# A change to a kernel

A Trainium2 kernel in raw Bass. Each change is traced through the code before it is run; then its result is given, and at the end why.

## The kernel

This version passes the check below. Parts that the changes do not touch are left out, as marked.

~~~python
from contextlib import ExitStack
import numpy as np
import concourse.bass as bass
from concourse import mybir
P = 128
F32 = mybir.dt.float32
F32R = mybir.dt.float32r
I32 = mybir.dt.int32
ALU = mybir.AluOpType
ACT = mybir.ActivationFunctionType
AX_X = mybir.AxisListType.X
BATCHES, TOKENS, DIM = 4, 512, 512
CTX = 256
HEADS, HDIM = 16, 32
# ... lines 15 to 17 left out
TT = TOKENS // P
TILES = BATCHES * TT
CC = DIM // P
GROUPS = HEADS * HDIM // P
GH = P // HDIM
STEPS = GROUPS * TT
ALL_STEPS = BATCHES * STEPS
ALL_GROUPS = BATCHES * GROUPS
# ... lines 26 to 28 left out
GU_SIZE, D_SIZE = SLOTS * 2 * DIM * EDIM, SLOTS * EDIM * DIM
# ... lines 30 to 35 left out
LOWEST = -3e38
PLACES = STEPS * GH
FFN_PLACE = BATCHES * PLACES + 4
QUERIES, KEYS = (-1, -1, 1, 1), (3, 5, 7, 7)
ROPE_RAW, ROPE_SUM = (1, 7), (4, 9)
# ... lines 41 to 55 stand in the diff
           low=(40, 41, 43, 44))
FIRST_LN1 = dict(LN1, stats=(22, 25, 27, 29), variance=(31,), scale=(34, 36, 37, 38), turn=(40, 41, 43, 44), copy=(40, 41, 43, 44),
                 low=(41, 42, 44, 45))
CROSS = dict(
    split_projection=(), split_y=(),
# ... lines 61 to 79 stand in the diff
def build(nc, x, ctxT, waT, wpT, wqT, wkT, bq, bk, wr, we, cosT, sinT, out):
    with ExitStack() as stack:
        def sb(name, shape, dt=F32):
            return stack.enter_context(nc.sbuf_tensor(name, shape, dt))
        def sem(name):
            return stack.enter_context(nc.semaphore(name))
        def under(name, shape, dt=F32):
            with ExitStack() as at:
                return at.enter_context(nc.sbuf_tensor(name, shape, dt))
        with ExitStack() as low:
            xnT_low = low.enter_context(nc.sbuf_tensor("xnT_low", [P, CC, TOKENS], F32R))
            wqk_high = [low.enter_context(nc.sbuf_tensor(f"wqk_high{g}", [P, CC, 2 * P], F32R)) for g in range(GROUPS)]
        acc = sb("acc", [P, TILES, DIM])
        ident = sb("ident", [P, P])
        onehot = sb("onehot", [P, 2, TILES, EXPERTS])
        weight = sb("weight", [P, 2, TILES])
        slot_i = sb("slot_i", [P, 2, TILES], I32)
        first_i = sb("first_i", [P, EXPERTS + 1], I32)
# ... lines 98 to 103 stand in the diff
            return attention.enter_context(nc.sbuf_tensor(name, shape, dt))
        cos_sb = sb("cos_sb", [P, TOKENS])
        sin_sb = sb("sin_sb", [P, TOKENS])
        xnT = under("xnT", [P, CC, TOKENS])
        xnT_high = sb("xnT_high", [P, CC, TOKENS], F32R)
        rope_a = [sb(f"rope_a{i}", [P, TOKENS]) for i in range(2)]
        rope_b = [sb(f"rope_b{i}", [P, TOKENS]) for i in range(2)]
        assert (2 + CC + 4) * TOKENS >= 2 * CC * EDIM + NF * DIM
        def stack_slot(slot):
            return [sb(f"{name}{slot}", [3 * HDIM, GH, TOKENS], F32R) for name in ("qs", "ks")]
        def group_weights(g):
            raw = under(f"wqk{g}", [P, CC, 2 * P])
# ... lines 116 to 121 stand in the diff
            wqk[g], wqk_low[g] = group_weights(g)
        v_sb = sb("v_sb", [P, TT, DIM])
        assert WEIGH_LAG == TT
        probs = [sb(f"probs{i}", [P, GH, (i + 1) * P]) for i in range(2)]
        mask = sb("mask", [P, TOKENS])
# ... lines 127 to 138 left out
        wp_high = under("wp_high", [P, TT, DIM], F32R)
        att_low = under("att_low", [P, TT, DIM], F32R)
        wv_high = sb("wv_high", [P, CC, DIM], F32R)
# ... lines 142 to 147 left out
        class Norm:
            def __init__(self, name):
# ... lines 150 to 152 left out
                self.rstd = sb(name + "_rstd", [P, TT])
                self.stats_made = sem(name + "_stats_made")
                self.var_made = sem(name + "_var_made")
                self.root_made = sem(name + "_root_made")
                self.scaled = sem(name + "_scaled")
# ... lines 158 to 163 stand in the diff
        attT = sb("attT", [P, TT, DIM])
        yT = sb("yT", [P, GROUPS, TOKENS])
        x2T_high = under("x2T_high", [P, TT, CC, P], F32R)
        xn_xT = sb("xn_xT", [P, TT, CC, P])
        silu_unused = sb("silu_unused", [P, 1])
# ... lines 169 to 178 left out
        RES = (BATCHES - 1) * TT
        def weight_pieces():
            values = [tuple(w[:, c:c + 2, :] for w in (wv_sb, wv_high, wv_low)) for c in (0, 2)]
            groups = [(wqk[g][:], wqk_high[g][:], wqk_low[g][:]) for g in range(GROUPS)]
            return [groups[0]] + values + groups[1:]
        def raw_x(t):
            return xn_xT[:, t, :, :].rearrange("p c n -> p (c n)")
        wp_sb = attT
        def logits_sb(p):
            return attT[:, 0, :] if p == BATCHES - 1 else xn[:, 0, :]
        def value_tile(b, t):
            if b == 0:
                return xn[:, t, :].rearrange("p (g n) -> p g n", g=GROUPS)
            if b == 3:
                return wqk[t // 2][:, (t % 2) * 2:(t % 2) * 2 + 2, :].rearrange("p a (g n) -> p (a g) n", n=P)
            return v_sb[:, t, :].rearrange("p (g n) -> p g n", g=GROUPS)
# ... lines 195 to 197 left out
        d_raw = sb("d_raw", [P, NF, DIM])
        gu_hi, d_hi, gu_lo, d_lo = [], [], [], []
        def weight_slot(k):
            gu_hi.append(sb(f"gu_hi{k}", [P, 2 * CC, EDIM], F32R))
            d_hi.append(sb(f"d_hi{k}", [P, NF, DIM], F32R))
            gu_lo.append(sb(f"gu_lo{k}", [P, 2 * CC, EDIM], F32R))
            d_lo.append(sb(f"d_lo{k}", [P, NF, DIM], F32R))
        weight_slot(0)
        class Path:
            def __init__(self, name, xT_bank, buffers):
                self.xT_bank = xT_bank
                self.buffers = buffers
                self.x = sb(name + "_x", [P, DIM])
# ... lines 211 to 231 left out
        y_sb = sb("y_sb", [P, DIM])
        yT_low = under("yT_low", [P, GROUPS, TOKENS], F32R)
        x2T_low = under("x2T_low", [P, TT, CC, P], F32R)
        picked = sb("picked", [P, 2, 2, DIM])
        yT_high = under("yT_high", [P, GROUPS, TOKENS], F32R)
        zero_row = sb("zero_row", [P, DIM])
# ... lines 238 to 248 left out
        before = sb("before", [P, TILES + 1, EXPERTS])
# ... lines 250 to 261 left out
        arrived = sb("arrived", [P, DIM])
        ps = stack.enter_context(nc.psum_tensor("ps", [P, 8, 512], F32))
        S_BANK, T_BANK, O_BANK, QK_BANK, X_BANK = 0, 2, 4, 5, 6
        HALVES = (slice(0, TOKENS // 2), slice(TOKENS // 2, TOKENS))
        FIRST_QK_BANKS = ((QK_BANK, O_BANK), (T_BANK, T_BANK + 1))
        FIRST_VALUE_BANKS = (T_BANK, T_BANK + 1, QK_BANK, O_BANK)
        def qk_bank(G, i):
            if i and G <= GROUPS:
                return O_BANK if G == 1 else X_BANK
            return QK_BANK
        def qk_places(G):
            if G in OWN_QUERIES:
                return OWN_QUERIES[G], OWN_KEYS[G]
            return (QUERIES, KEYS) if G % GROUPS else (FIRST_QUERIES, FIRST_KEYS)
# ... lines 276 to 284 stand in the diff
                return X_BANK + t % 2
            return X_BANK if t % 2 == (b == 1) else QK_BANK
# ... lines 287 to 292 stand in the diff
            return LAST_BANKS[t] if p == BATCHES - 1 else X_BANK + 1
        SPLIT_PLACES = tuple((BATCHES - 1) * PLACES + at for at in (51, 52, 53, 55, 65, 67))
        CONSTS, LANE_PART = 7, 4
        WARM = 13
        SHARED_PLACES = 1 + 3 * TILES
# ... lines 298 to 308 left out
        INVERSE_COLS = [slice(TOKENS - P, TOKENS)] * (TT - 1) + [slice(TOKENS - 2 * P, TOKENS - P)]
# ... lines 310 to 316 left out
        def group_start(G):
            b, g = divmod(G, GROUPS)
            return b * PLACES + (g - 1) * STEPS if g else (b - 1) * PLACES
        def units_at(place, early_at, first_at, at):
            return [(G, i) for G in range(1, ALL_GROUPS)
                    for i, when in enumerate(early_at[G] if G in early_at else at if G % GROUPS else first_at)
# ... lines 323 to 325 left out
        def tiles_at(place, start, at):
            return [t for t, when in enumerate(at) if start + when == place]
# ... lines 328 to 339 left out
        w_split = sem("w_split")
# ... lines 341 to 349 left out
        v_mm = sem("v_mm")
        v_done = sem("v_done")
        qk_mm = sem("qk_mm")
        rope_raw = sem("rope_raw")
# ... lines 354 to 378 left out
        e_nb = sem("e_nb")
        e_exp = sem("e_exp")
        e_rsum = sem("e_rsum")
        a_ready = sem("a_ready")
# ... lines 383 to 388 stand in the diff
        y_made = sem("y_made")
        y_split = sem("y_split")
        xm_mm = sem("xm_mm")
        xm_added = sem("xm_added")
# ... lines 393 to 401 left out
        hi_made = sem("hi_made")
        lo_made = sem("lo_made")
# ... lines 404 to 456 left out
        def _(sp):
            def stack_high(G, i, half=0, cols=slice(0, TOKENS), done=stacked):
                sp.wait_ge(rope_high, unit(G, i, half) + 1)
                for j in ((0, 1), (0, 2))[i]:
                    sp.dma_start(stacks[G % 2][i][j * HDIM:(j + 1) * HDIM, :, cols].bitcast(F32),
                                 rope_b[i][:, cols]).then_inc(done, 16)
            def stack_low(G, i, half=0, cols=slice(0, TOKENS), done=stacked):
                j = (2, 1)[i]
                sp.wait_ge(rope_done, unit(G, i, half) + 1)
                sp.dma_start(stacks[G % 2][i][j * HDIM:(j + 1) * HDIM, :, cols].bitcast(F32),
                             rope_a[i][:, cols]).then_inc(done, 16)
# ... lines 468 to 470 left out
            def load_x(b):
# ... lines 472 to 475 left out
                sp.dma_start(xn_xT[:].rearrange("p t c n -> p t (c n)"), x_v[b]).then_inc(x_more[b - 1], 16)
# ... lines 477 to 481 left out
            def load_projection(p):
                if p:
                    sp.wait_ge(xm_mm, p * TT)
# ... lines 485 to 491 left out
            def store_xT(p):
                sp.wait_ge(norm3.copied, p * TT + TT)
                for t in range(TT):
                    sp.dma_start(xT_v[:, p * TT + t, :, :], xn_xT[:, t, :, :]).then_inc(xT_stored, 16)
            gu_v = we[0:GU_SIZE].rearrange("(r p n) -> p r n", p=P, n=EDIM)
            d_v = we[GU_SIZE:GU_SIZE + D_SIZE].rearrange("(r n) -> r n", n=DIM)
# ... lines 498 to 506 left out
            def load_group_weights(g, i, loaded):
                col = i * DIM + g * P
# ... lines 509 to 517 left out
            sp.dma_start(wv_sb[:], wa_v[:, :, 2 * DIM:3 * DIM]).then_inc(wv_loaded, 16)
            for g in range(1, GROUPS):
                for i in range(2):
                    load_group_weights(g, i, wqk_more)
            for half, done in enumerate((stacked_first, stacked)):
                stack_high(0, 0, half, HALVES[half], done)
                stack_low(0, 0, half, HALVES[half], done)
            def load_tokens(j):
                t = j % TILES
                if j:
                    sp.wait_ge(shared.xT_done, j)
                sp.dma_start(shared.x[:].rearrange("p (c n) -> p c n", c=CC), xT_v[:, t, :, :])\
                    .then_inc(shared.x_loaded, 16)
# ... lines 531 to 536 stand in the diff
                for G, i in units_at(place, OWN_SUM, FIRST_ROPE_SUM, ROPE_SUM):
                    stack_high(G, i)
# ... lines 539 to 544 stand in the diff
                                     (wr_sb[:], wr.rearrange("(c p) n -> p c n", p=P)),
                                     (bias_sb[:, 0:1], bq), (bias_sb[:, 1:2], bk)):
                        sp.dma_start(dst, src).then_inc(w_loaded, 16)
                    load_context(0)
                b, at = divmod(place, PLACES)
# ... lines 550 to 558 left out
                if place == LOAD_ACC:
                    sp.wait_ge(qk_mm, unit(ALL_GROUPS - 1, 1) + 1)
                    sp.wait_ge(v_mm, TILES)
# ... lines 562 to 565 left out
                    load_weights(0)
                if place == FIRST_TOKENS:
                    sp.wait_ge(xT_stored, 16 * TT * (BATCHES - 2))
                    sp.wait_ge(pv_mm, (BATCHES - 1) * STEPS)
                    load_tokens(0)
# ... lines 571 to 576 stand in the diff
                        store_xT(p)
            load_residual(BATCHES - 1)
            load_tokens(1)
            sp.dma_start(acc[:, 2 * TT:RES, :], mixed_v[:, 2 * TT:RES, :]).then_inc(acc_loaded, 16)
# ... lines 581 to 599 left out
            sp.dma_start(y_d[2 * TILES * P:, :].rearrange("(a p) d -> p a d", p=P),
                         zero_row[:].unsqueeze(1).to_broadcast([P, spare, DIM])).then_inc(y_cleared, 16)
# ... lines 602 to 619 left out
            for half, cols in enumerate(HALVES):
                sp.wait_ge(last_out, half + 1)
                sp.dma_start(out_v[:, TILES - 1, cols], acc[:, TILES - 1, cols]).then_inc(stored, 16)
            sp.wait_ge(stored, 16 * (TILES + 1))
        @block.gpsimd
        def _(pool):
# ... lines 626 to 639 left out
            def first_root(half):
                tiles = slice(half * TT // 2, (half + 1) * TT // 2)
# ... lines 642 to 644 left out
            def times_sine(G, i, half=0, cols=slice(0, TOKENS)):
                low = rope_a[i][:, cols]
                pool.wait_ge(rope_raw, 2 * unit(G, i, half) + 1)
                nc.gpsimd.tensor_tensor(low, low, sin_sb[:, cols], ALU.mult).then_inc(rope_sine, 1)
            def low_of_sum(G, i, half=0, cols=slice(0, TOKENS)):
                low, high = rope_a[i][:, cols], rope_b[i][:, cols]
                pool.wait_ge(rope_high, unit(G, i, half) + 1)
                nc.gpsimd.tensor_tensor(low.bitcast(F32R), low, high, ALU.subtract).then_inc(rope_done, 1)
            def cross(place):
                for p, since, when in cross_at(place):
                    if since in when["second_variance"]:
                        root(norm2, p)
                    if since in when["third_variance"]:
# ... lines 658 to 666 left out
            for place in range(FFN_PLACE):
                for G, i in units_at(place, OWN_RAW, FIRST_ROPE_RAW, ROPE_RAW):
                    times_sine(G, i)
                for G, i in units_at(place, OWN_SUM, FIRST_ROPE_SUM, ROPE_SUM):
# ... lines 671 to 730 left out
        def _(act):
            def copy_turned(norm, k, t, dst, bank, done):
                act.wait_ge(norm.turned, k * TT + t + 1)
                nc.scalar.copy(dst, ps[:, bank, :].rearrange("p (c n) -> p c n", c=CC)).then_inc(done, 1)
            def copy_first_turned(b, t):
                dst = xnT_high if b else xnT
                copy_turned(norm1, b, t, dst[:, :, t * P:(t + 1) * P], first_bank(b, t), norm1.copied)
            pieces = weight_pieces()
            def weight_high(k):
                raw, high, low = pieces[k]
                nc.scalar.copy(high, raw).then_inc(w_high, 1)
# ... lines 742 to 748 left out
            def copy_probsT(n, h):
# ... lines 750 to 753 left out
                nc.scalar.copy(probsT[n % 2][:, h, 0:w], ps[:, T_BANK + h % 2, 0:w]).then_inc(pT_done, 1)
            def copy_inverse(n):
# ... lines 756 to 759 left out
                nc.scalar.copy(inverseT[:, G % 2, i * P:(i + 1) * P], ps[:, T_BANK, INVERSE_COLS[i]])\
                    .then_inc(inverse_done, 1)
            def copy_values(b, t, bank):
                act.wait_ge(v_mm, b * TT + t + 1)
                if b == 2:
                    act.wait_ge(pv_mm, b * STEPS)
                nc.scalar.copy(value_tile(b, t), ps[:, bank, :].rearrange("p (g n) -> p g n", g=GROUPS)).then_inc(v_done, 1)
            def cross(place):
                for p, since, when in cross_at(place):
                    for i in tiles_at(since, 0, when["context_copy"]):
# ... lines 770 to 772 left out
                    for t in tiles_at(since, 0, when["energy_exp"]):
# ... lines 774 to 781 left out
                    for c in tiles_at(since, 0, when["split_projection"]):
                        act.wait_ge(wp_loaded, 16 * BATCHES)
                        act.wait_ge(v_mm, TILES)
                        nc.scalar.copy(wp_high[:, c, :], wp_sb[:, c, :]).then_inc(wp_made, 1)
                    for g in tiles_at(since, 0, when["split_y"]):
                        act.wait_ge(pv_mm, ALL_STEPS)
                        act.wait_ge(yT_done, p * GROUPS + g + 1)
                        nc.scalar.copy(yT_high[:, g, :], yT[:, g, :]).then_inc(y_made, 1)
# ... lines 790 to 807 stand in the diff
                        act.wait_ge(r_mm, p + 1)
                        if p < BATCHES - 1:
                            act.wait_ge(xn3_stored, 16 * (p + 1))
                        nc.scalar.copy(logits_sb(p), ps[:, X_BANK, :]).then_inc(r_copied, 1)
                    if since in when["route_exp"]:
                        act.wait_ge(r_shift, p + 1)
                        nc.scalar.activation(r_sc[:], r_t[:], ACT.Exp).then_inc(r_exp, 1)
            def high_part(n, buf, i):
                src, dst = weight_chunks(gu_raw, d_raw)[i], weight_chunks(gu_hi[buf], d_hi[buf])[i]
                nc.scalar.copy(dst, src).then_inc(hi_made, 1)
            def attend(place):
# ... lines 819 to 830 left out
                for b in range(BATCHES):
                    for t in tiles_at(place, b * PLACES, value_places(b)[1]):
                        copy_values(b, t, QK_BANK if b else FIRST_VALUE_BANKS[t])
                for b in range(1, BATCHES):
                    for t in tiles_at(place, (b - 1) * PLACES, first_norm_places(b)["copy"]):
# ... lines 836 to 848 left out
            def turn(path, j):
# ... lines 850 to 856 left out
                nc.scalar.copy(path.xT_hi[buf][:], source.rearrange("p (c n) -> p c n", c=CC)).then_inc(path.xT_hi_done, 1)
# ... lines 858 to 860 left out
            def hidden_high(path, j):
                act.wait_ge(path.hT_mm, j + 1)
                nc.scalar.copy(h_hi[:], ps[:, HT_BANK, 0:NF * P].rearrange("p (f n) -> p f n", f=NF))\
                    .then_inc(path.h_hi_done, 1)
            def put_routed(j):
                act.wait_ge(routed.y_mm, j + 1)
                act.wait_ge(y_stored, j * 16 + 16)
                nc.scalar.copy(y_sb[:], ps[:, Y_BANK, :]).then_inc(routed.y_out, 1)
            def stack_first_keys(half, done):
                cols = HALVES[half]
                act.wait_ge(rope_high, unit(0, 1, half) + 1)
                for j in (0, 2):
                    act.dma_start(stacks[0][1][j * HDIM:(j + 1) * HDIM, :, cols].bitcast(F32), rope_b[1][:, cols])\
                        .then_inc(done, 16)
                act.wait_ge(rope_done, unit(0, 1, half) + 1)
                act.dma_start(stacks[0][1][HDIM:2 * HDIM, :, cols].bitcast(F32), rope_a[1][:, cols]).then_inc(done, 16)
            for t in range(TT):
                copy_first_turned(0, t)
            for half, done in enumerate((stacked_first, stacked)):
                stack_first_keys(half, done)
# ... lines 881 to 932 left out
            for f in range(NF):
                nc.scalar.copy(h_hi[:, f, :], ps[:, LAST_HT_BANKS[f], 0:P]).then_inc(last_high, 1)
        @block.tensor
        def _(pe):
# ... lines 937 to 940 left out
            def turn_tile(norm, k, t, bank):
                pe.wait_ge(norm.scaled, k * TT + t + 1)
                for c in range(CC):
                    part = xn_xT[:, t, c, :] if norm is norm1 else xn[:, t, c * P:(c + 1) * P]
                    last = nc.tensor.transpose(ps[:, bank, c * P:(c + 1) * P], part, ident[:])
                last.then_inc(norm.turned, 1)
            def turn_first(b, t):
                if t < 2:
                    if b == 1 or t == 1:
                        pe.wait_ge(rope_raw, 2 * unit(GROUPS * b - 1, t if b == 1 else 1) + 2)
                    else:
                        pe.wait_ge(aT_done, (b - 2) * TT + 3)
# ... lines 953 to 955 left out
            def turn_second(p, t):
                if p < BATCHES - 1:
                    if t == 0:
                        pe.wait_ge(aT_done, p * TT + TT)
                    else:
                        pe.wait_ge(norm2.copied, p * TT + t)
                else:
                    pe.wait_ge(aT_done, p * TT + t + 1)
                turn_tile(norm2, p, t, second_bank(p, t))
            def turn_third(p, t):
                if t < 2:
                    pe.wait_ge(xm_added, p * TT + t + 3)
                elif p < BATCHES - 1:
                    pe.wait_ge(norm3.copied, p * TT + t - 1)
                else:
                    pe.wait_ge(norm2.copied, p * TT + t + 1)
                turn_tile(norm3, p, t, turn_bank(p, t))
            def project_qk(G, i, chunks, bank, cols=slice(0, TOKENS)):
                b, g = divmod(G, GROUPS)
                if 0 in chunks and G:
                    if i:
                        before = (G - 1, 1) if bank == X_BANK else (0, 1) if bank == O_BANK else (G, 0)
                        pe.wait_ge(rope_raw, 2 * unit(*before) + 2)
                    elif g == 0:
# ... lines 980 to 989 stand in the diff
                    pe.wait_ge(w_split, WEIGHTS_SPLIT[g])
                at = slice(i * P, (i + 1) * P)
                high, low = wqk_high[g], wqk_low[g]
                products = ((high, xnT_high), (high, xnT_low), (low, xnT_high)) if b else ((wqk[g], xnT),)
                for c in chunks:
                    for k, (w, xT) in enumerate(products):
                        last = nc.tensor.matmul(ps[:, bank, cols], w[:, c, at], xT[:, c, cols],
                                                start=(c == 0 and k == 0), stop=(c == CC - 1 and k == len(products) - 1))
                if CC - 1 in chunks:
                    last.then_inc(qk_mm, 1)
            def values(b, t, chunks, bank=QK_BANK):
                if 0 in chunks:
                    if b == 0:
# ... lines 1003 to 1018 stand in the diff
                        v = nc.tensor.matmul(ps[:, bank, :], xT[:, c, t * P:(t + 1) * P], w[:, c, :],
                                             start=(c == 0 and k == 0), stop=(c == CC - 1 and k == len(products) - 1))
                if CC - 1 in chunks:
                    v.then_inc(v_mm, 1)
# ... lines 1023 to 1034 left out
            def turn_probs(n, h):
                pe.wait_ge(exp_done, GH * n + h + 1)
                if n == 0 and h < 2:
                    pe.wait_ge(v_done, h + 1)
# ... lines 1039 to 1052 left out
            def weigh(n):
                G, i = divmod(n, TT)
                b, g = divmod(G, GROUPS)
# ... lines 1056 to 1058 left out
                if g == 0:
                    pe.wait_ge(v_done, b * TT + i + 1)
# ... lines 1061 to 1068 left out
            def project_out(p, t, g):
# ... lines 1070 to 1076 left out
                if p < BATCHES - 1:
                    pe.wait_ge(yT_done, p * GROUPS + g + 1)
                    products = ((yT, wp_sb),)
                else:
                    pe.wait_ge(wp_split, g + 1)
                    pe.wait_ge(y_split, g + 1)
                    products = ((yT_high, wp_high), (yT_low, wp_high), (yT_high, wp_low))
                for k, (y, w) in enumerate(products):
                    out_mm = nc.tensor.matmul(ps[:, X_BANK + t % 2, :], y[:, g, t * P:(t + 1) * P], w[:, g, :],
                                              start=(g == 0 and k == 0), stop=(g == GROUPS - 1 and k == len(products) - 1))
                if g == 0:
                    out_mm.then_inc(proj_first, 1)
                if g == GROUPS - 1:
                    out_mm.then_inc(proj_mm, 1)
            def project_context(p, i):
                if i == 0:
                    if p == 0:
                        pe.wait_ge(w_loaded, 16 * W_LOADS)
                        pe.wait_ge(norm1.copied, 2 * TT)
                    else:
                        pe.wait_ge(norm3.copied, p * TT)
                    pe.wait_ge(ctx_loaded, p * 16 + 16)
                elif p:
# ... lines 1100 to 1112 left out
            def turn_attention(p, t):
# ... lines 1114 to 1116 left out
                elif p < BATCHES - 1:
                    pe.wait_ge(aT_done, p * TT + t - 1)
                for c in range(TT):
                    last = nc.tensor.transpose(ps[:, turn_bank(p, t), c * P:(c + 1) * P],
                                               xn[:, t, c * P:(c + 1) * P], ident[:])
                last.then_inc(aT_mm, 1)
            def mix(p, t, chunks):
                if 0 in chunks:
                    if p == BATCHES - 1:
                        pe.wait_ge(norm2.copied, p * TT + t + 1)
                    if t == 0:
                        pe.wait_ge(aT_done, p * TT + TT)
                        pe.wait_ge(norm2.copied, p * TT + 1)
                        if p + 2 < BATCHES:
                            pe.wait_ge(xnT_low_done, (p + 1) * TT + 3)
                    elif t == 1:
                        if p < BATCHES - 1:
# ... lines 1134 to 1142 stand in the diff
                                                start=(c == 0 and k == 0), stop=(c == TT - 1 and k == len(products) - 1))
                if TT - 1 in chunks:
                    last.then_inc(xm_mm, 1)
            def router(p):
                pe.wait_ge(norm3.copied, p * TT + TT)
                for c in range(CC):
                    last = nc.tensor.matmul(ps[c * HDIM:(c + 1) * HDIM, X_BANK, :], wr_sb[:, c, :], xn_xT[:, :, c, :],
# ... lines 1150 to 1156 left out
            def cross(place):
                for p, since, when in cross_at(place):
                    for i in tiles_at(since, 0, when["context"]):
                        project_context(p, i)
                    for t in tiles_at(since, 0, when["energy"]):
# ... lines 1162 to 1165 left out
                    for t in tiles_at(since, 0, when["attention_turn"]):
                        turn_attention(p, t)
                    for t in tiles_at(since, 0, when["second_turn"]):
                        turn_second(p, t)
                    for t in range(TT):
                        chunks = chunks_at(since, 0, when["mix"][t])
                        if chunks:
                            mix(p, t, chunks)
                    for t in tiles_at(since, 0, when["third_turn"]):
# ... lines 1175 to 1179 left out
            def attend(place):
# ... lines 1181 to 1203 left out
                for b in range(1, BATCHES):
                    for t in tiles_at(place, (b - 1) * PLACES, first_norm_places(b)["turn"]):
# ... lines 1206 to 1236 left out
            for half in range(2):
                for t in (2 * half, 2 * half + 1):
                    if half:
                        pe.wait_ge(norm1.copied, t - 1)
                    turn_tile(norm1, 0, t, X_BANK + t % 2)
                pe.wait_ge(norm1.copied, 2 * half + 2)
# ... lines 1243 to 1247 left out
            pe.wait_ge(wqk_more, (GROUPS - 1) * 2 * 16)
            for place in range(FFN_PLACE):
                attend(place)
            for place in range(SHARED_PLACES):
# ... lines 1252 to 1260 left out
                for part in tiles_at(place, 0, TABLE_PLACES):
# ... lines 1262 to 1328 left out
            for half, cols in enumerate(HALVES):
                for f, (f0, fn) in enumerate(HCHUNKS):
                    if half == 0:
                        pe.wait_ge(last_low, f + 1)
                    for i, (h, w) in enumerate(((h_hi, d_hi[1]), (h_hi, d_lo[1]), (h_lo, d_hi[1]))):
                        last = nc.tensor.matmul(ps[:, LAST_Y_BANKS[half], cols], h[0:fn, f, :], w[0:fn, f, cols],
# ... lines 1335 to 1337 left out
        def _(dve):
# ... lines 1339 to 1350 left out
            def scale(norm, k, b, t):
                if t == 0:
                    dve.wait_ge(norm.root_made, k + 1 + (norm is norm1 and k > 0))
                source, dst = (raw_x(t), raw_x(t)) if norm is norm1 else (acc[:, RES + t, :], xn[:, t, :])
                nc.vector.tensor_scalar(dst, source, norm.mv[:, t, 0:1], norm.rstd[:, t:t + 1],
                                        ALU.subtract, ALU.mult).then_inc(norm.scaled, 1)
            pieces = weight_pieces()
            def weight_low(k):
                raw, high, low = pieces[k]
                dve.wait_ge(w_high, k + 1)
                if k in (1, 2):
                    dve.wait_ge(v_mm, TT)
                else:
                    dve.wait_ge(qk_mm, unit(max(k - 2, 0), 1, 1 if k == 0 else 0) + 1)
                nc.vector.tensor_tensor(low, raw, high.bitcast(F32), ALU.subtract).then_inc(w_split, 1)
            swap = [i ^ GH for i in range(32)]
            def rope_products(G, i, bank, half=0, cols=slice(0, TOKENS)):
                raw, low, high = ps[:, bank, cols], rope_a[i][:, cols], rope_b[i][:, cols]
# ... lines 1369 to 1371 left out
                dve.wait_ge(qk_mm, unit(G, i, half) + 1)
                pass_wait(dve)
                nc.vector.stream_shuffle(low, raw, swap).then_inc(rope_raw, 1)
                nc.vector.tensor_tensor(high, raw, cos_sb[:, cols], ALU.mult).then_inc(rope_raw, 1)
            def rope_add(G, i, half=0, cols=slice(0, TOKENS)):
                low, high = rope_a[i][:, cols], rope_b[i][:, cols]
                dve.wait_ge(rope_sine, unit(G, i, half) + 1)
                dve.wait_ge(rope_raw, 2 * unit(G, i, half) + 2)
                nc.vector.tensor_tensor(low, low, high, ALU.add).then_inc(rope_sum, 1)
                dve.wait_ge(rope_sum, unit(G, i, half) + 1)
# ... lines 1382 to 1403 left out
            def normalise(G):
                b, g = divmod(G, GROUPS)
# ... lines 1406 to 1409 left out
                elif b:
# ... lines 1411 to 1421 left out
            def first_norm(place):
                b = place // PLACES + 1
                if b < BATCHES:
                    start = (b - 1) * PLACES
                    for t in tiles_at(place, start, first_norm_places(b)["stats"]):
# ... lines 1427 to 1432 left out
                    for t in tiles_at(place, start, first_norm_places(b)["scale"]):
                        scale(norm1, b, b, t)
                    for t in tiles_at(place, start, first_norm_places(b)["low"]):
                        dve.wait_ge(norm1.copied, b * TT + t + 1)
                        cols = slice(t * P, (t + 1) * P)
                        nc.vector.tensor_tensor(xnT_low[:, :, cols], ps[:, first_bank(b, t), :].rearrange("p (c n) -> p c n", c=CC),
                                                xnT_high[:, :, cols].bitcast(F32), ALU.subtract).then_inc(xnT_low_done, 1)
# ... lines 1440 to 1449 left out
            def route(b, part):
# ... lines 1451 to 1458 left out
                if part == 0:
# ... lines 1460 to 1462 left out
                    nc.vector.tensor_tensor(r_t[:], r_lg[:], wide(r_m[:]), ALU.subtract).then_inc(r_shift, 1)
                def pick(k, values, scratch):
                    tiles = slice(b * TT, b * TT + TT)
# ... lines 1466 to 1484 left out
            def cross(place):
                for p, since, when in cross_at(place):
                    for t in tiles_at(since, 0, when["energy_max"]):
                        energy_max(p, t)
                    for t in tiles_at(since, 0, when["energy_divide"]):
                        divide(p, t)
                    for t in range(TT):
                        if since == when["add_projected"][t]:
                            add_to_residual(p, t, proj_mm, proj_added)
                        if since == when["second_stats"][t]:
                            dve.wait_ge(proj_added, p * TT + t + 1)
                            pass_wait(dve)
                            tile_stats(norm2, p, t)
                    for c in tiles_at(since - 1, 0, when["split_projection"]):
                        dve.wait_ge(wp_made, c + 1)
                        nc.vector.tensor_tensor(wp_low[:, c, :], wp_sb[:, c, :], wp_high[:, c, :].bitcast(F32), ALU.subtract)\
                            .then_inc(wp_split, 1)
                    for g in tiles_at(since, 0, when["split_y"]):
# ... lines 1503 to 1525 stand in the diff
                        if since == when["third_stats"][t]:
                            dve.wait_ge(xm_added, p * TT + t + 1)
                            pass_wait(dve)
                            tile_stats(norm3, p, t)
                    if since in when["third_variance"]:
                        variances(norm3, p)
                    for t in tiles_at(since, 0, when["third_scale"]):
                        dve.wait_ge(norm2.turned, p * TT + t + 1)
# ... lines 1534 to 1536 left out
            def low_part(n, buf, i):
                dve.wait_ge(hi_made, n * WC + (i + 1))
                src, high, dst = (weight_chunks(gu, d)[i] for gu, d in
                                  ((gu_raw, d_raw), (gu_hi[buf], d_hi[buf]), (gu_lo[buf], d_lo[buf])))
                nc.vector.tensor_tensor(dst, src, high.bitcast(F32), ALU.subtract).then_inc(lo_made, 1)
            def first_stats(half):
# ... lines 1543 to 1552 left out
                at = slice(2 * half, 2 * half + 2)
                nc.vector.tensor_scalar(norm1.veps[:, at], norm1.mv[:, at, 1], EPS, None, ALU.add).then_inc(norm1.var_made, 1)
            def attend(place):
# ... lines 1556 to 1564 left out
                for G, i in units_at(place, OWN_RAW, FIRST_ROPE_RAW, ROPE_RAW):
                    rope_products(G, i, qk_bank(G, i))
                for G, i in units_at(place, OWN_SUM, FIRST_ROPE_SUM, ROPE_SUM):
# ... lines 1568 to 1588 left out
            def count_tokens():
# ... lines 1590 to 1594 left out
                for step in range(TILES.bit_length() - 1):
                    by = 1 << step
                    src, dst = sums_to[step % 2], sums_to[1 - step % 2]
                    count[0] += 1
                    nc.vector.tensor_copy(dst[:, 0:by, :], src[:, 0:by, :]).then_inc(d_link, 1)
                    link(nc.vector.tensor_tensor(dst[:, by:, :], src[:, by:, :], src[:, 0:TILES - by, :], ALU.add))
# ... lines 1601 to 1630 left out
            def mark_lanes(part):
                at = slice(part * LANE_PART, (part + 1) * LANE_PART)
# ... lines 1633 to 1635 left out
            def turn(path, j):
# ... lines 1637 to 1639 left out
                nc.vector.tensor_tensor(path.xT_lo[buf][:], source.rearrange("p (c n) -> p c n", c=CC),
                                        path.xT_hi[buf][:].bitcast(F32), ALU.subtract).then_inc(path.xT_done, 1)
# ... lines 1642 to 1644 left out
            def hidden_low(path, j):
                dve.wait_ge(path.h_hi_done, j + 1)
                nc.vector.tensor_tensor(h_lo[:], ps[:, HT_BANK, 0:NF * P].rearrange("p (f n) -> p f n", f=NF),
                                        h_hi[:].bitcast(F32), ALU.subtract).then_inc(path.hT_done, 1)
# ... lines 1649 to 1747 left out
            for j in range(TILES, 2 * TILES):
# ... lines 1749 to 1755 left out
                else:
                    for f in range(NF):
                        dve.wait_ge(last_high, f + 1)
                        nc.vector.tensor_tensor(h_lo[:, f, :], ps[:, LAST_HT_BANKS[f], 0:P], h_hi[:, f, :].bitcast(F32),
                                                ALU.subtract).then_inc(last_low, 1)
                t = j - TILES
                if t >= LAG:
                    if t < TILES // 2:
                        add_picked(t - LAG)
                    elif t == TILES // 2:
# ... lines 1766 to 1770 left out
            for half, cols in enumerate(HALVES):
                dve.wait_ge(last_y, half + 1)
                at = acc[:, TILES - 1, cols]
                nc.vector.tensor_tensor(at, at, ps[:, LAST_Y_BANKS[half], cols], ALU.add).then_inc(last_out, 1)
# ... lines 1775 to 1783 left out
def features_first(w):
    queries_keys = w[:2 * DIM].reshape(2, GROUPS, GH, HDIM, DIM).transpose(0, 1, 3, 2, 4).reshape(2 * DIM, DIM)
    return np.concatenate([queries_keys, w[2 * DIM:]]).T
def kernel(**inputs):
# ... lines 1788 to 1795 left out
    arrays = {
        "x": i["x"].reshape(BATCHES * TOKENS, DIM),
# ... lines 1798 to 1808 left out
    args = [nc.dram_tensor(k, v.shape, mybir.dt.from_np(v.dtype), kind="ExternalInput").ap() for k, v in arrays.items()]
    out = nc.dram_tensor("out", (BATCHES * TOKENS, DIM), F32, kind="ExternalOutput").ap()
    build(nc, *args, out)
    r = _run(nc, [arrays], core_ids=[0])
    return r.results[0]["out"].reshape(BATCHES, TOKENS, DIM)
~~~

## The check

Each version is built for the chip and then run in the instruction-level simulator with its race detector on. The run must end, and the outputs must be finite and agree with the reference within bounds. A version can fail by a data race, a semaphore race, a deadlock, NaN or inf, wrong values, a read of memory that it has not written, or a refusal by the build. The simulator fills memory that was never written with NaN and refuses most reads of bytes that still belong to an earlier tile.

## Change 1, to the kernel above

~~~diff
--- before.py
+++ after.py
@@ -41,15 +41,13 @@
 FIRST_QUERIES, FIRST_KEYS = (45, 45, 46, 47), (50, 51, 51, 52)
 FIRST_ROPE_RAW, FIRST_ROPE_SUM = (47, 53), (49, 55)
 SPLIT_WEIGHTS = (18, 46, 52, 57, 70, 78)
-VALUES = ((-5, -5, -3, -3), (9, 9, 10, 10), (11, 12, 12, 14), (24, 24, 25, 26))
-VALUE_COPIES = (-3, 10, 14, 26)
-SAME_VALUES = ((9, 9, 10, 11), (14, 15, 15, 16), (24, 24, 24, 24), (25, 25, 26, 26))
-SAME_VALUE_COPIES = (13, 16, 24, 26)
+VALUES = ((9, 9, 10, 11), (14, 15, 15, 16), (24, 24, 24, 24), (25, 25, 26, 26))
+VALUE_COPIES = (13, 16, 24, 26)
 OWN_QUERIES = {1: (1, 1, 1, 4), 2: (-2, -2, -1, 0), 3: (-11, -9, -6, -2), 4: (46, 47, 47, 48),
-               10: (1, 1, 2, 2), 15: (-1, -1, 1, 1)}
-OWN_KEYS = {1: (3, 7, 7, 7), 2: (0, 2, 3, 3), 3: (-1, 1, 3, 3), 4: (48, 49, 51, 51), 10: (4, 5, 7, 7), 15: (3, 3, 4, 5)}
-OWN_RAW = {1: (5, 8), 2: (0, 5), 3: (0, 7), 4: (49, 55), 10: (2, 7), 15: (1, 6)}
-OWN_SUM = {1: (7, 10), 2: (3, 8), 3: (3, 9), 4: (51, 57), 10: (5, 9), 15: (3, 8)}
+               6: (1, 1, 2, 2), 10: (1, 1, 2, 2), 14: (1, 1, 2, 2), 15: (-1, -1, 1, 1)}
+OWN_KEYS = {1: (3, 7, 7, 7), 2: (0, 2, 3, 3), 3: (-1, 1, 3, 3), 4: (48, 49, 51, 51), 6: (4, 5, 7, 7), 10: (4, 5, 7, 7), 14: (4, 5, 7, 7), 15: (3, 3, 4, 5)}
+OWN_RAW = {1: (5, 8), 2: (0, 5), 3: (0, 7), 4: (49, 55), 6: (2, 7), 10: (2, 7), 14: (2, 7), 15: (1, 6)}
+OWN_SUM = {1: (7, 10), 2: (3, 8), 3: (3, 9), 4: (51, 57), 6: (5, 9), 10: (5, 9), 14: (5, 9), 15: (3, 8)}
 FIRST_VALUES = ((-1, -1, -1, -1), (5, 7, 7, 9), (9, 10, 10, 10), (10, 10, 12, 13))
 FIRST_VALUE_COPIES = (-1, 10, 11, 14)
 LN1 = dict(stats=(13, 15, 17, 19), variance=(22,), scale=(25, 27, 28, 29), turn=(39, 40, 42, 43), copy=(39, 40, 42, 43),
@@ -61,19 +59,19 @@
     project=((17, 18, 19, 19), (23, 24, 25, 26), (22, 23, 25, 30), (30, 31, 31, 32)), add_projected=(20, 26, 31, 32),
     context=(2, 8), context_copy=(7, 9),
     energy=(12, 13, 15, 16), energy_max=(12, 13, 15, 16), energy_exp=(14, 15, 16, 21), energy_divide=(15, 18, 21, 25),
-    attention_turn=(32, 34, 34, 35), attention_copy=(33, 34, 35, 35),
-    second_stats=(23, 31, 31, 32), second_variance=(33,), second_scale=(36, 37, 40, 41), second_turn=(40, 41, 42, 43),
-    second_copy=(40, 41, 42, 43),
-    mix=((44, 44, 45, 45), (46, 46, 49, 49), (47, 47, 53, 55), (55, 55, 57, 57)), add_mixed=(46, 49, 55, 57),
-    third_stats=(47, 51, 55, 58), third_variance=(59,), third_scale=(60, 60, 60, 63), third_turn=(61, 61, 62, 65),
+    attention_turn=(32, 34, 35, 36), attention_copy=(33, 34, 35, 36), attention_low=(34, 35, 36, 37),
+    second_stats=(23, 31, 31, 32), second_variance=(33,), second_scale=(37, 38, 38, 40), second_turn=(41, 43, 44, 45),
+    second_copy=(41, 43, 44, 45), second_low=(42, 43, 44, 45),
+    mix=((46, 46, 47, 47), (48, 48, 49, 49), (51, 51, 53, 54), (54, 55, 56, 56)), add_mixed=(48, 50, 55, 57),
+    third_stats=(50, 51, 56, 58), third_variance=(59,), third_scale=(60, 60, 60, 63), third_turn=(61, 61, 62, 65),
     third_copy=(61, 62, 63, 64), store_mixed=(59,), store=(63,), store_turned=(67,), router=(67,), router_copy=(68,), router_turn=(69,), route=(70, 72, 87), route_exp=(70,))
 LAST_CROSS = dict(
     CROSS, context=(2, 7), context_copy=(7, 9), energy=(10, 12, 14, 15), energy_max=(10, 12, 14, 15),
     energy_exp=(12, 14, 15, 16), energy_divide=(14, 18, 19, 20),
     split_projection=(4, 5, 6, 8), split_y=(14, 14, 15, 16),
     project=((16, 16, 17, 18), (18, 18, 19, 19), (20, 20, 21, 21), (22, 22, 23, 23)), add_projected=(18, 20, 22, 24),
-    second_stats=(19, 21, 23, 25), second_variance=(26,), attention_turn=(25, 25, 26, 26), attention_copy=(25, 26, 26, 27),
-    second_scale=(27, 28, 28, 29), second_turn=(29, 29, 30, 30), second_copy=(29, 30, 30, 31),
+    second_stats=(19, 21, 23, 25), second_variance=(26,), attention_turn=(25, 25, 26, 26), attention_copy=(25, 26, 26, 27), attention_low=(25, 26, 26, 27),
+    second_scale=(27, 28, 28, 29), second_turn=(29, 29, 30, 30), second_copy=(29, 30, 30, 31), second_low=(29, 30, 30, 31),
     mix=((33, 33, 34, 34), (35, 35, 36, 36), (37, 37, 38, 38), (39, 39, 40, 40)), add_mixed=(35, 37, 39, 41),
     third_stats=(36, 38, 40, 42), third_variance=(43,), third_scale=(45, 45, 46, 46), third_turn=(47, 47, 48, 48),
     third_copy=(47, 48, 48, 49), store_mixed=(), router=(50,), router_copy=(51,), router_turn=(52,), route=(53, 55, 56), route_exp=(54,))
@@ -98,6 +96,7 @@
         xn3_d = nc.dram_tensor("xn3_d", [BATCHES * TOKENS, DIM], F32).ap()
         xT_d = nc.dram_tensor("xT_d", [TILES, P, CC, P], F32).ap()
         mixed_d = nc.dram_tensor("mixed_d", [(BATCHES - 1) * TOKENS, DIM], F32).ap()
+        values_d = nc.dram_tensor("values_d", [P, CC, DIM], F32).ap()
         y_d = nc.dram_tensor("y_d", [ROUTED_TILES * P, DIM], F32).ap()
         attention = stack.enter_context(ExitStack())
         def sb(name, shape, dt=F32):
@@ -116,6 +115,7 @@
             return raw, sb(f"wqk_low{g}", [P, CC, 2 * P], F32R)
         stacks = [stack_slot(0), None]
         wv_sb = under("wv_sb", [P, CC, DIM])
+        att_part = under("att_part", [P, TT, DIM], F32R)
         wv_low = sb("wv_low", [P, CC, DIM], F32R)
         wqk, wqk_low = [None] * GROUPS, [None] * GROUPS
         for g in (3, 2):
@@ -158,6 +158,7 @@
                 self.turned = sem(name + "_turned")
                 self.copied = sem(name + "_copied")
         norm1, norm2, norm3 = Norm("norm1"), Norm("norm2"), Norm("norm3")
+        x2T_part = under("x2T_part", [P, TT, CC, P], F32R)
         xn = sb("xn", [P, TT, DIM])
         wp_low = under("wp_low", [P, TT, DIM], F32R)
         att_high = under("att_high", [P, TT, DIM], F32R)
@@ -276,9 +277,7 @@
         def unit(G, i, half=0):
             return 2 * G + i + 2 if G else 2 * half + i
         def value_places(b):
-            if b == 2:
-                return SAME_VALUES, SAME_VALUE_COPIES
-            return (FIRST_VALUES, FIRST_VALUE_COPIES) if b == 0 else (VALUES, VALUE_COPIES)
+            return (VALUES, VALUE_COPIES) if b else (FIRST_VALUES, FIRST_VALUE_COPIES)
         WEIGHTS_SPLIT = {0: 1, 1: 4, 2: 5, 3: 6}
         def first_bank(b, t):
             if b == 0:
@@ -287,6 +286,8 @@
         def first_norm_places(b):
             return LN1 if b > 1 else FIRST_LN1
         LAST_BANKS = (X_BANK, X_BANK + 1, T_BANK, O_BANK)
+        def low_parts(p):
+            return (x2T_low, att_low) if p == BATCHES - 1 else (x2T_part, att_part)
         def turn_bank(p, t):
             return LAST_BANKS[t] if p == BATCHES - 1 else X_BANK + t % 2
         def second_bank(p, t):
@@ -383,6 +384,8 @@
         aT_mm = sem("aT_mm")
         aT_done = sem("aT_done")
         aT_high = sem("aT_high")
+        values_saved = sem("values_saved")
+        values_back = sem("values_back")
         x2_high = sem("x2_high")
         wp_made = sem("wp_made")
         wp_split = sem("wp_split")
@@ -531,6 +534,7 @@
             BEFORE_LAST = 8
             RAW_X, RESIDUAL, LOAD_ACC = 8, 3, (BATCHES - 1) * PLACES + 48
             LAST_PROJECTION = (BATCHES - 1) * PLACES + 62
+            SAVE_VALUES = 66
             FIRST_TOKENS = (BATCHES - 1) * PLACES + 56
             WEIGHTS_PLACE = group_start(ALL_GROUPS - 1) + ROPE_SUM[1]
             for place in range(FFN_PLACE):
@@ -539,6 +543,9 @@
                     stack_low(G, i)
                 if place == group_start(1) + OWN_SUM[1][1]:
                     load_x(1)
+                if place == SAVE_VALUES:
+                    sp.wait_ge(w_split, 3)
+                    sp.dma_start(values_d, wv_low[:].bitcast(F32)).then_inc(values_saved, 16)
                 if place == group_start(2) + OWN_SUM[2][1]:
                     for dst, src in ((wq_sb[:], wqT.rearrange("(c p) n -> p c n", p=P)),
                                      (wk_sb[:], wkT.rearrange("(c p) n -> p c n", p=P)),
@@ -571,6 +578,10 @@
                 for p, since, when in cross_at(place):
                     if since in when["store_mixed"]:
                         store_mixed(p)
+                        if p + 2 < BATCHES:
+                            sp.wait_ge(xm_mm, p * TT + TT)
+                            sp.wait_ge(values_saved, 16)
+                            sp.dma_start(wv_low[:].bitcast(F32), values_d).then_inc(values_back, 16)
                     if since in when["store"]:
                         store_xn3(p)
                     if since in when["store_turned"]:
@@ -790,18 +801,14 @@
                     for t in tiles_at(since, 0, when["attention_copy"]):
                         act.wait_ge(aT_mm, p * TT + t + 1)
                         act.wait_ge(proj_mm, p * TT + TT)
-                        dst, done = (att_high, aT_high) if p == BATCHES - 1 else (attT, aT_done)
-                        nc.scalar.copy(dst[:, :, t * P:(t + 1) * P],
-                                       ps[:, turn_bank(p, t), :].rearrange("p (c n) -> p c n", c=TT)).then_inc(done, 1)
+                        nc.scalar.copy(att_high[:, :, t * P:(t + 1) * P],
+                                       ps[:, turn_bank(p, t), :].rearrange("p (c n) -> p c n", c=TT)).then_inc(aT_high, 1)
                     for t in tiles_at(since, 0, when["second_copy"]):
                         if p:
                             act.wait_ge(xT_stored, 16 * TT * p)
                         if p + 2 < BATCHES:
                             act.wait_ge(norm1.turned, (p + 2) * TT + t + 1)
-                        if p < BATCHES - 1:
-                            copy_turned(norm2, p, t, xn_xT[:, t, :, :], second_bank(p, t), norm2.copied)
-                        else:
-                            copy_turned(norm2, p, t, x2T_high[:, t, :, :], second_bank(p, t), x2_high)
+                        copy_turned(norm2, p, t, x2T_high[:, t, :, :], second_bank(p, t), x2_high)
                     for t in tiles_at(since, 0, when["third_copy"]):
                         copy_turned(norm3, p, t, xn_xT[:, t, :, :], turn_bank(p, t), norm3.copied)
                     if since in when["router_copy"]:
@@ -980,10 +987,10 @@
                         pe.wait_ge(xnT_low_done, (b - 1) * TT + TT)
                     elif G == 1:
                         pe.wait_ge(rope_raw, 2 * unit(0, 0) + 2)
-                    elif b == 2 and g == 1:
+                    elif b and g == 1:
                         pe.wait_ge(rope_raw, 2 * unit(G - 1, 1) + 2)
                     else:
-                        pe.wait_ge(v_done, b * TT + ((0, 2, 4) if b == 2 else (1, 3, 4))[g - 1])
+                        pe.wait_ge(v_done, b * TT + ((0, 2, 4) if b else (1, 3, 4))[g - 1])
                         if b == 0:
                             pe.wait_ge(rope_raw, 2 * unit(G - 1, 0) + 2)
                 if 0 in chunks and b:
@@ -1003,16 +1010,14 @@
                         before = (unit(0, 0, 1), unit(0, 1, 1), unit(1, 0), unit(1, 1))[t]
                         pe.wait_ge(rope_raw, 2 * before + 2)
                     elif t == 0:
-                        pe.wait_ge(rope_raw, 2 * unit(GROUPS * b + (b == 2), 1) + 2)
+                        pe.wait_ge(rope_raw, 2 * unit(GROUPS * b + 1, 1) + 2)
                         pe.wait_ge(w_split, 3)
-                    elif b == 2 and t != 2:
+                        if b >= 2:
+                            pe.wait_ge(values_back, 16 * (b - 1))
+                    elif t == 2:
+                        pe.wait_ge(rope_raw, 2 * unit(GROUPS * b + 2, 1) + 2)
+                    else:
                         pe.wait_ge(v_done, b * TT + t)
-                    elif t == 1:
-                        pe.wait_ge(rope_raw, 2 * unit(GROUPS * b + 1, 1) + 2)
-                    elif t == 2 and b != 2:
-                        pe.wait_ge(v_done, b * TT + 2)
-                    else:
-                        pe.wait_ge(rope_raw, 2 * unit(GROUPS * b + 2, 1) + 2)
                 products = ((xnT_high, wv_high), (xnT_low, wv_high), (xnT_high, wv_low)) if b else ((xnT, wv_sb),)
                 for c in chunks:
                     for k, (xT, w) in enumerate(products):
@@ -1134,9 +1139,8 @@
                             pe.wait_ge(norm2.copied, p * TT + TT)
                     else:
                         pe.wait_ge(xm_added, p * TT + t - 1)
-                products = ((xn_xT, attT),)
-                if p == BATCHES - 1:
-                    products = ((x2T_high, att_high), (x2T_low, att_high), (x2T_high, att_low))
+                x2_low, aT_low = low_parts(p)
+                products = ((x2T_high, att_high), (x2_low, att_high), (x2T_high, aT_low))
                 for c in chunks:
                     for k, (xT, aT) in enumerate(products):
                         last = nc.tensor.matmul(ps[:, X_BANK + t % 2, :], xT[:, t, c, :], aT[:, c, :],
@@ -1503,23 +1507,25 @@
                         dve.wait_ge(y_made, g + 1)
                         nc.vector.tensor_tensor(yT_low[:, g, :], yT[:, g, :], yT_high[:, g, :].bitcast(F32), ALU.subtract)\
                             .then_inc(y_split, 1)
-                    if p == BATCHES - 1:
-                        for t in tiles_at(since, 0, when["attention_copy"]):
-                            dve.wait_ge(aT_high, t + 1)
-                            cols = slice(t * P, (t + 1) * P)
-                            nc.vector.tensor_tensor(att_low[:, :, cols], ps[:, turn_bank(p, t), :].rearrange("p (c n) -> p c n", c=TT),
-                                                    att_high[:, :, cols].bitcast(F32), ALU.subtract).then_inc(aT_done, 1)
+                    for t in tiles_at(since, 0, when["attention_low"]):
+                        dve.wait_ge(aT_high, p * TT + t + 1)
+                        if p + 1 < BATCHES:
+                            dve.wait_ge(v_mm, (p + 2) * TT)
+                            dve.wait_ge(values_saved, 16)
+                        cols = slice(t * P, (t + 1) * P)
+                        nc.vector.tensor_tensor(low_parts(p)[1][:, :, cols],
+                                                ps[:, turn_bank(p, t), :].rearrange("p (c n) -> p c n", c=TT),
+                                                att_high[:, :, cols].bitcast(F32), ALU.subtract).then_inc(aT_done, 1)
                     if since in when["second_variance"]:
                         variances(norm2, p)
                     for t in tiles_at(since, 0, when["second_scale"]):
                         dve.wait_ge(aT_mm, p * TT + t + 1)
                         scale(norm2, p, p, t)
-                    if p == BATCHES - 1:
-                        for t in tiles_at(since, 0, when["second_copy"]):
-                            dve.wait_ge(x2_high, t + 1)
-                            nc.vector.tensor_tensor(x2T_low[:, t, :, :],
-                                                    ps[:, second_bank(p, t), :].rearrange("p (c n) -> p c n", c=CC),
-                                                    x2T_high[:, t, :, :].bitcast(F32), ALU.subtract).then_inc(norm2.copied, 1)
+                    for t in tiles_at(since, 0, when["second_low"]):
+                        dve.wait_ge(x2_high, p * TT + t + 1)
+                        nc.vector.tensor_tensor(low_parts(p)[0][:, t, :, :],
+                                                ps[:, second_bank(p, t), :].rearrange("p (c n) -> p c n", c=CC),
+                                                x2T_high[:, t, :, :].bitcast(F32), ALU.subtract).then_inc(norm2.copied, 1)
                     for t in range(TT):
                         if since == when["add_mixed"][t]:
                             add_to_residual(p, t, xm_mm, xm_added)
~~~

### Trace

1. Hunks in order.
 - Tables: `VALUES` becomes the old `SAME_VALUES`. Groups 6 and 14 get group 10's places. Cross places move, and `attention_low` and `second_low` are new.
 - `values_d`: new DRAM tensor.
 - `att_part`: `under`, between `wv_sb` and `wv_low`.
 - `x2T_part`: `under`, before `xn`.
 - `value_places`: one form for b>=1.
 - `low_parts`: `x2T_part`/`att_part` for p<3.
 - Semaphores `values_saved`, `values_back`.
 - SP: a save at place 66, a restore after `store_mixed`.
 - ACT: attention and second copies always write `att_high`/`x2T_high` and raise `aT_high`/`x2_high`.
 - PE: qk and value waits; `mix` always has three products.
 - DVE: low subtracts for all p.

2. Places. PLACES = 64. Cross p follows batch p's attention, so since s is place (p+1)*64+s. The old plain values of b=3 began at 187 and now begin at 201.

3. QK bank 5 in b=1. Group 5 has raw at 65 and 71. Value t0 runs 73-75 (copy 77) and t1 78-80 (copy 80). Group 6 has queries 81-82 (raw 82) and keys 84-87 (raw 87). t2 is at 88, t3 at 89-90, and group 7 starts at 95. Waits: t0 has `unit(GROUPS * b + 1, 1)`, group 6 has v_done b*4+2, t2 has `unit(GROUPS * b + 2, 1)`, group 7 has v_done b*4+4. Each names the previous reader of the bank. Group 5 waits for rope_raw of (4,1), which follows (4,0), the user of bank 5. This closes; b=3 is the same shift.

4. Value destinations. b=3 writes `wqk[t // 2]`, the bytes of `wqk_low[0]` and `wqk_low[1]`. Their last readers are groups 12 and 13, done by 199, and the copies start at 205. PE runs these in order before the values, and the copies wait on `v_mm`.

5. Weight splits. Group 6 needs w_split 5, made at 72; group 7 needs 6, made at 80. The save waits `w_split, 3`, so both `wv_low` halves (k=1,2) are made.

6. Is `wv_low` intact when read? b=1 reads the original. DVE writes `att_part` only after `v_mm, (p + 2) * TT` and `values_saved, 16`. The restore waits `xm_mm, p * TT + TT`. b=2 waits values_back 16 and b=3 waits 32. The second restore cannot be issued before mix p=1, which follows values b=2 on PE, so 16 has one meaning. This closes between those names.

7. `x2T_part` shares bytes with `xn`. The low of tile t waits `x2_high`; that copy waited `norm2.turned`, so PE has read `xn[:, t]`. norm3's scale writes `xn` after `variances(norm3)`, hence after all four `xm_added`. Safe.

8. `att_high` has `attT`'s bytes (`wp_sb` too) and is written after `proj_mm, p * TT + TT`, as before. `x2T_high` has `xn_xT`'s bytes; the waits on `xT_stored` and `norm1.turned` remain.

9. PSUM banks 6/7. Attention turn t=2 waits aT_done p*4+1, now raised by DVE after ACT's copy, so both readers are finished. `turn_second` uses bank 7 only and waits aT_done +4, then norm2.copied +t. `turn_first` t=0 waits aT_done +3 for bank 6. mix t=0 waits xnT_low_done (p+1)*4+3, and t=1 waits norm2.copied +4. No reader is left behind.

10. Deadlock question. Attention goes turn 32,34,35,36; copy 33..36; low 34..37. PE 35 needs DVE 34, which needs ACT 33. Second goes turn 41,43,44,45; copy the same; low 42..45. PE 43 needs DVE 42. Mix t=2 at 51 needs the add at 48; t=3 at 54 needs the add at 50. No cycle.

11. What else owns the bytes of `att_part`? In floats per partition from `cos_sb`: cos and sin 1024, `xnT_high` 2048, `rope_a` and `rope_b` 2048, in total 5120. `stack_slot(0)` adds 2*2048, reaching 9216. Then `wv_sb`, `att_part` and `wv_low` lie at 9216..11264, `wqk_low[3]` and `[2]` reach 13312, and `v_sb` reaches 15360. The assert `(2 + CC + 4) * TOKENS >= 2 * CC * EDIM + NF * DIM` shows that the raw FFN weights are laid over the first 5120 after the attention stack is released. The release lines and the values of EDIM and NF are left out.

12. After `d_raw`, `weight_slot(0)` stacks gu_hi, d_hi, gu_lo and d_lo, then comes `self.x` of the first Path. With EDIM near 352 and NF=3, raw is 4352, gu_hi reaches 7168, d_hi 8704, gu_lo 11520 and d_lo 13056, and the path's x lies at 13056..13568. That agrees with `FIRST_TOKENS` waiting for `pv_mm, (BATCHES - 1) * STEPS`, the last readers of `v_sb`. For EDIM=256 the slot ends at exactly 9216, and the first Path's x itself lies on `att_part`. In either layout FFN storage falls on it.

13. Times for p=2: `att_part` is written at 226..229 and read by mix at places 238..248. `SPLIT_PLACES` = 192 + (51, 52, 53, 55, 65, 67) = 243, 244, 245, 247, and so on. One place after each of the first four DVE runs `low_part(0, ...)`, writing the chunks of `gu_lo[0]`. Its printed wait is only `hi_made`. At 245 a middle chunk of gu_lo lies in 9216..11264, while mix t=3 reads every c from `att_part` at 246..248, and t=2 reads until 246.

14. Does another wait close it? The printed `v_mm, TILES` and `qk_mm` waits at LOAD_ACC (240) protect the old tenant, `wv_low`, not mix p=2. DVE's own `add_mixed` of t=3 for p=2 is at 249, after the four splits. DVE at 244 has seen only xm_mm +1 (add at 240), or +2 (242). Nothing printed orders the subtract behind mix t=2 and t=3. With EDIM=256 the clash would instead be `load_tokens(0)` at 248, whose waits (`xT_stored`, `pv_mm`) also omit xm_mm of p=2. DVE and PE are independent engines, as the Trainium skill's architecture page states, so a semaphore is required.

15. Weighing. The value moves, the save and restore and the PSUM handovers hold. The open fault is the third use of `att_part` (p=2), whose bytes FFN weight storage takes over while mix is still reading them. Wrong values could follow, but the unordered accesses would be reported first. The doubt is the unprinted EDIM, chunk layout and attend waits. The forecast is a data race.

Verdict before the run: it fails with a data race (chance of passing: 27 in 100).

### Result

The version failed with a data race.

~~~text
RaceCondition: Single-core race (core 0)
READ(att_part) without proper synchronization with prior op WRITE(gu_lo0) which is DVE instruction #1094, but this READ is only synchronized with DVE instructions through #1093.
Prior Instruction I-11948 : DVE TensorTensor wait:S[hi_made]>=1 out=[dt.float32r@gu_lo0_set:[[2816, 128], [1, 704]]] in=[dt.float32@gu_raw_set:[[2816, 128], [1, 704]], dt.float32@gu_hi0_set:[[2816, 128], [1, 704]]] op=AluOpType.subtract  update:S[lo_made]++1
Current Instruction I-6667 :  PE Matmult out=[dt.float32@ps_set+3584:[[4096, 128], [1, 512]]] in=[dt.float32r@att_part_set:[[2048, 128], [1, 512]], dt.float32r@x2T_high_set+1536:[[2048, 128], [1, 128]]] start_tensor_calc=False stop_tensor_calc=False tile_size=(128, 128) tile_position=(0, 0) 
~~~

## Trying a fix

Steps 12 to 14 found it. Row length 2816 confirms EDIM 352; `hi_made` >= 1 and 704 elements name chunk 0, floats 8704 to 9408. The reader is mix p=2, t=3, c=0 (`x2T_high` offset 1536, bank 7). The four `gu_lo` splits must follow that mix.

~~~diff
--- before.py
+++ after.py
@@ -293,5 +293,5 @@
         def second_bank(p, t):
             return LAST_BANKS[t] if p == BATCHES - 1 else X_BANK + 1
-        SPLIT_PLACES = tuple((BATCHES - 1) * PLACES + at for at in (51, 52, 53, 55, 65, 67))
+        SPLIT_PLACES = tuple((BATCHES - 1) * PLACES + at for at in (59, 60, 61, 63, 65, 67))
         CONSTS, LANE_PART = 7, 4
         WARM = 13
~~~

The first split moves to place 251. DVE's add of mix t=3 stands at 249 and likely waits for `xm_mm` 12, so every read of `att_part` is finished. The shift of 8 keeps each split's position within a four-place step, and chunk order stays. The risk is an unprinted wait on `lo_made` or `hi_made`, or a second overlap not yet reported; both look less likely than a pass. Chance of passing: 82 in 100.

The patched version passed the check.

The run confirms that moving the splits to 251, 252, 253 and 255 removes the race, with no second fault; the patched version was not run on a chip. It cures the fault and keeps the whole change, but gives up overlapping those splits with mix p=2. "must follow that mix" is too strong: other bytes for that low part would also do. The `xm_mm` 12 wait was a guess at left-out lines, marked likely.

## Why change 1 failed

Where a new tenant's write and the last read of the old tenant's bytes are on different engines, a wait, or a chain of waits, must order the write after the read. The message names such a pair, the `gu_lo0` write on DVE and the `att_part` read on PE, with no order between them. The Trainium skill's architecture overview gives the ground: engines run independently unless a semaphore orders them. Before the change only `wv_sb` and then `wv_low` used these bytes during attention, so the splits had only to follow the last value products. Which wait orders them so is not fully printed. In the change, mix p=2 reads the bytes later than those products. A chip can therefore read FFN low parts instead of attention low parts; the size of the error was not run.

The trace in hindsight. The forecast was right. Steps 11 to 14 decided it: the byte range of `att_part`, the layout with EDIM near 352, the split places against mix until 248, and the missing order.

Step 13 chose "a middle chunk of gu_lo" at 245; the first chunk, at 244, already overlaps and is the one reported. Steps 11 and 12 rested on left-out EDIM, NF and release lines, and step 14 on left-out attend waits. Step 14 also says that the LOAD_ACC waits protect `wv_low`. The printed lines do not show that: `xnT_low` and `wqk_high` lie under `acc`, so those waits may be there for the load of `acc`, and the condition over `load_weights(0)` may be among the left-out lines. The result settles EDIM, which drops the EDIM=256 branch with `load_tokens(0)`, and confirms that no unseen wait orders the pair. Step 6's save and restore reasoning agrees with the patched version, which keeps them and passes.

To carry over. When a scratch buffer is laid under a weight buffer and used for more batches, check its last read against every later tenant of those bytes, including storage allocated after a stack is released; waits written for the old tenant do not by themselves cover the new reader.
